# A change to a kernel

A Trainium2 kernel in Tile. Each change is traced through the code before it is run; then its result is given, and at the end why.

## The inputs

From the reference program:

~~~python
kernel_name = 'mk_conv_attn_hybrid_d2_conv_nchw128_12d5b2'
~~~

The reference program's inputs, by name, type and shape:

~~~text
x: float32 [4, 128, 64, 64]
L0_conv_ln_w: float32 [128]
L0_conv_ln_b: float32 [128]
L0_conv_lc_fc1_w: float32 [128, 1, 3, 3]
L0_conv_lc_fc1_b: float32 [128]
L0_conv_lc_ln_w: float32 [128]
L0_conv_lc_ln_b: float32 [128]
L0_conv_lc_fc2_w: float32 [128, 128]
L0_conv_lc_fc2_b: float32 [128]
L0_conv_in_proj_w: float32 [128, 32]
L0_conv_conv1d_w: float32 [64, 4]
L0_conv_conv1d_b: float32 [64]
L0_conv_x_proj_w: float32 [34, 64]
L0_conv_dt_proj_w: float32 [64, 2]
L0_conv_dt_proj_b: float32 [64]
L0_conv_A_log: float32 [64, 16]
L0_conv_D_skip: float32 [64]
L0_conv_out_proj_w: float32 [32, 64]
L0_conv_proj_w: float32 [128, 128]
L0_conv_proj_b: float32 [128]
L0_conv_skip_scale: float32 [1]
L1_attn_W_qkv: float32 [128, 384]
L1_attn_b_qkv: float32 [384]
L1_attn_W_proj: float32 [128, 128]
L1_attn_b_proj: float32 [128]
L1_ffn_router_w: float32 [128, 8]
L1_ffn_router_b: float32 [8]
L1_ffn_expert_w: float32 [8, 128, 128]
L1_ffn_expert_b: float32 [8, 128]
~~~

## The kernel

This version passes the check below. Parts that the changes do not touch are left out, as marked.

~~~python
from collections import deque
from contextlib import ExitStack
import concourse.bass as bass
import concourse.tile as tile
from concourse import mybir
from concourse.masks import make_identity
from concourse._compat import with_exitstack
F32 = mybir.dt.float32
F32R = mybir.dt.float32r
I32 = mybir.dt.int32
AF = mybir.ActivationFunctionType
ALU = mybir.AluOpType
AX = mybir.AxisListType
PSUM = bass.MemoryType.PSUM
P = 128
C = 128
EPS = 1e-5
BLK = 512
NT = BLK // P
IMG = 64
DI = 64
NST = 16
DH = 32
NH = 4
NE = 8
ATT_SCALE = 1.0 / (128.0**0.5)
SCORE_MAX = 50.0
VALUE_MAX = 1e12
@with_exitstack
def conv_mamba_attn_moe_kernel(ctx: ExitStack, tc: tile.TileContext, t: dict):
    nc = tc.nc
    x, out = t["x"], t["out"]
    B, _, L = x.shape
    NB = L // BLK
    NTILE = L // P
    ROWS = BLK // IMG
    const = ctx.enter_context(tc.tile_pool(name="const", bufs=1))
    small = ctx.enter_context(tc.tile_pool(name="small", bufs=4))
    dram = ctx.enter_context(tc.tile_pool(name="dram", bufs=2, space=bass.MemoryType.DRAM))
    tsave = dram.tile([B, P, NTILE * C], F32, name="tsave", bufs=1)
    setup = ExitStack()
    scratch = setup.enter_context(tc.tile_pool(name="scratch", bufs=1))
    def load(name, shape=None, src=None, eng=nc.sync, pool=const):
        src = t[name] if src is None else src
        w = pool.tile(list(shape or src.shape), F32, name=f"w_{name}")
        eng.dma_start(out=w, in_=src)
        return w
    ident = const.tile([P, P], F32, name="ident")
    make_identity(nc, ident)
    ones = const.tile([1, P], F32, name="ones")
    nc.gpsimd.memset(ones, 1.0)
    mhalf = const.tile([P, NT], F32, name="mhalf")
    nc.gpsimd.memset(mhalf, -0.5)
    rev = const.tile([P, NE], F32, name="rev")
# ... lines 55 to 61 left out
    wv, wp, rw, ew, eb8 = (load(k, eng=nc.scalar) for k in ("wv", "wp", "rw", "ew", "eb8"))
# ... lines 63 to 69 left out
    taps = const.tile([P, 9, P], F32, name="taps")
    for k in range(9):
        nc.vector.tensor_scalar_mul(taps[:, k, :], ident, fc1w[:, k : k + 1])
    inxc = const.tile([P, 2, P], F32, name="inxc")
# ... lines 74 to 76 left out
    amat = const.tile([P, NST], F32, name="amat")
    nc.scalar.activation(amat, alog, AF.Exp)
    nc.vector.tensor_scalar_mul(amat, amat, -1.0)
    wdt = const.tile([P, P], F32, name="wdt")
    crow = const.tile([P, C], F32, name="crow")
    general = const.tile([1, 1], I32, name="general")
    with (
        tc.tile_pool(name="bound", bufs=1) as bd,
        tc.tile_pool(name="ps_w", bufs=2, space=PSUM) as ps_w,
    ):
        pw = ps_w.tile([P, P], F32, name="pw")
        nc.tensor.matmul(pw, lhsT=xdt, rhs=dtT, start=True, stop=True)
        nc.vector.tensor_copy(wdt, pw)
        pw = ps_w.tile([P, P], F32, name="pw")
        nc.tensor.matmul(pw[0:1, :], lhsT=bvc, rhs=wp, start=True, stop=True)
        crow1 = bd.tile([1, C], F32, name="crow1")
        nc.vector.tensor_add(crow1, pw[0:1, :], bp)
        pw = ps_w.tile([P, P], F32, name="pw")
        nc.tensor.matmul(pw, lhsT=ones, rhs=crow1, start=True, stop=True)
        nc.vector.tensor_copy(crow, pw)
        sq = bd.tile([P, 2 * NH + 1], F32, name="sq")
        nc.vector.memset(sq, 0.0)
        bsq = bd.tile([DH, 2 * NH], F32, name="bsq")
        for i, (w, bias) in enumerate(((wqn, bqn), (wkn, bkn))):
            for h in range(NH):
                r = slice(DH * h, DH * h + DH)
                pw = ps_w.tile([P, P], F32, name="pw")
                nc.tensor.matmul(pw[0:DH, 0:DH], lhsT=w[:, r], rhs=w[:, r], start=True, stop=True)
                g = bd.tile([DH, DH], F32, name="g", bufs=2)
                nc.vector.tensor_copy(g, pw[0:DH, 0:DH])
                pw = ps_w.tile([P, P], F32, name="pw")
# ... lines 108 to 114 left out
        g = bd.tile([P, C], F32, name="gv")
        nc.vector.tensor_mul(g, wv, wv)
        nc.vector.tensor_reduce(sq[:, 2 * NH : 2 * NH + 1], g, AX.X, ALU.add)
        col1 = bd.tile([P, 1], F32, name="col1")
        nc.vector.memset(col1, 1.0)
        pw = ps_w.tile([P, P], F32, name="pw")
        nc.tensor.matmul(pw[0:1, 0 : 2 * NH + 1], lhsT=col1, rhs=sq, start=True, stop=True)
        norm = bd.tile([1, 2 * NH + 1], F32, name="norm")
        nc.vector.tensor_copy(norm, pw[0:1, 0 : 2 * NH + 1])
        pw = ps_w.tile([P, P], F32, name="pw")
        nc.tensor.matmul(pw[0:1, 0 : 2 * NH], lhsT=col1[0:DH, :], rhs=bsq, start=True, stop=True)
        bnorm = bd.tile([1, 2 * NH], F32, name="bnorm")
        nc.vector.tensor_copy(bnorm, pw[0:1, 0 : 2 * NH])
        power = bd.tile([1, 4 * NH], F32, name="power")
        nc.gpsimd.memset(power[:, 0 : 2 * NH], 0.125)
        nc.gpsimd.memset(power[:, 2 * NH :], 0.5)
        wn = bd.tile([1, 2 * NH], F32, name="wn")
        nc.gpsimd.tensor_tensor(wn, norm[:, 0 : 2 * NH], power[:, 0 : 2 * NH], ALU.pow)
        nc.gpsimd.tensor_tensor(bnorm, bnorm, power[:, 2 * NH :], ALU.pow)
        most = bd.tile([1, 2 * NH], F32, name="most")
        nc.vector.scalar_tensor_tensor(most, wn, 1.001 * float(C) ** 0.5, bnorm, ALU.mult, ALU.add)
        score = bd.tile([1, NH], F32, name="score")
        nc.vector.tensor_mul(score, most[:, 0:NH], most[:, NH:])
        fine = bd.tile([1, NH + 1], F32, name="fine")
# ... lines 139 to 142 left out
        ok = bd.tile([1, 1], F32, name="ok")
# ... lines 144 to 147 left out
    def any_scores(whole, tok):
        wq, wk, bq, bk, bv, bp = (load(k, pool=whole) for k in ("wq", "wk", "bq", "bk", "bv", "bp"))
        def normalised(src, psum):
            st = small.tile([P, NT, 6], F32, name="st")
            mv = small.tile([P, NT, 2], F32, name="mv")
# ... lines 153 to 156 left out
            rs = small.tile([P, NT], F32, name="rs")
            nc.gpsimd.tensor_scalar_add(rs, mv[:, :, 1], EPS)
            nc.gpsimd.tensor_tensor(rs, rs, mhalf, ALU.pow)
            xt = tok.tile([P, NT, C], F32, name="xt")
# ... lines 161 to 165 left out
        def transposed(src, psum):
            ps = psum.tile([P, BLK], F32, tag="work", name="ps_t")
            for j in range(NT):
                nc.tensor.transpose(ps[:, j * P : (j + 1) * P], src[:, j, :], ident)
            return ps
        def summed(ps, terms):
            for i, (lhsT, rhs) in enumerate(terms):
                nc.tensor.matmul(ps, lhsT=lhsT, rhs=rhs, start=i == 0, stop=i == len(terms) - 1)
        def experts(o, t_tok, xf, lg):
            if True:
                with (
                    tc.tile_pool(name="moe", bufs=2) as moe,
                    tc.tile_pool(name="ps_ex", bufs=2, space=PSUM) as ps_ex,
                    tc.tile_pool(name="ps_moe", bufs=2, space=PSUM) as psum,
                ):
                    wide = [P, NTILE, NE]
                    def routed(name, last=NE):
                        return moe.tile([P, NTILE, last], F32, name=name, bufs=1)
# ... lines 184 to 192 left out
                    def largest(src, tag):
                        top, f, pick = routed(f"top{tag}", 1), routed(f"f{tag}", 1), routed(f"pick{tag}")
                        nc.vector.tensor_reduce(top, src, AX.X, ALU.max)
                        nc.vector.tensor_tensor(pick, src, top.to_broadcast(wide), ALU.is_equal)
                        nc.vector.tensor_mul(pick, pick, revb)
                        nc.vector.tensor_reduce(f, pick, AX.X, ALU.max)
                        nc.vector.tensor_tensor(pick, pick, f.to_broadcast(wide), ALU.is_equal)
                        return top, pick
# ... lines 201 to 210 left out
                    for i in range(NB):
                        for j in range(NT):
                            k = NT * i + j
                            ex = ps_ex.tile([P, NE, C], F32, name="ex")
# ... lines 215 to 226 left out
                        ps = psum.tile([P, BLK], F32, tag="work", name="ps_p")
# ... lines 228 to 231 left out
                        prT = moe.tile([NE, BLK], F32, name="prT")
                        nc.scalar.copy(prT, ps[0:NE, :])
                        ps = psum.tile([P, BLK], F32, tag="work", name="ps_f")
# ... lines 235 to 240 left out
                        res = moe.tile([P, BLK], F32, name="res")
                        nc.scalar.copy(res, ps)
                        nc.sync.dma_start(out=o[:, i * BLK : (i + 1) * BLK], in_=res)
        def layer1_any(o, t_tok, xa):
            with ExitStack() as es:
                att = es.enter_context(tc.tile_pool(name="att", bufs=1))
                qT = [att.tile([P, L], F32, name=f"qT{hp}") for hp in range(2)]
                kT = [att.tile([P, L], F32, name=f"kT{hp}") for hp in range(2)]
                v = att.tile([P, NTILE, NH, 2 * DH], F32, name="v")
                nc.gpsimd.memset(v[:, :, :, DH:], 1.0)
                lg = att.tile([P, NTILE, NE], F32, name="lg")
                with tc.tile_pool(name="ps_qkv", bufs=4, space=PSUM) as psum:
                    for i in range(NB):
                        s = slice(i * BLK, (i + 1) * BLK)
                        for hp in range(2):
                            for dst, w, bias in ((qT, wq, bq), (kT, wk, bk)):
                                ps = psum.tile([P, BLK], F32, tag="work", name="ps_qk")
# ... lines 258 to 261 left out
                        ps = psum.tile([P, NT, NH, DH], F32, tag="work", name="ps_v")
# ... lines 263 to 268 left out
                xf = whole.tile([P, L], F32, tag="xcm", name="xf")
                with (
                    tc.tile_pool(name="sm", bufs=2) as sm,
                    tc.tile_pool(name="ps_sc", bufs=3, space=PSUM) as ps_sc,
                    tc.tile_pool(name="ps_av", bufs=1, space=PSUM) as ps_av,
                    tc.tile_pool(name="ps_att", bufs=1, space=PSUM) as psum,
                ):
                    def row_max(qb):
                        mx = sm.tile([P, NH, NT, NB], F32, name="mx")
                        for hp in range(2):
                            for j in range(NT):
                                k = NT * qb + j
                                for kb in range(NB):
                                    sc = ps_sc.tile([P, 2, BLK], F32, tag="sc", name="sc1")
# ... lines 283 to 293 left out
                        neg = sm.tile([P, NH, NT], F32, name="neg")
                        nc.vector.tensor_reduce(neg, mx, AX.X, ALU.max, negate=True)
                        for h in range(NH):
                            r = 64 * (h % 2) + DH
                            ps = psum.tile([P, BLK], F32, tag="work", name="ps_m")
# ... lines 299 to 306 left out
                    def attended(qb, sums):
                        s = slice(qb * BLK, (qb + 1) * BLK)
                        for hp in range(2):
                            av = ps_av.tile([P, BLK], F32, name="av")
                            for k in range(NTILE):
                                sc = ps_sc.tile([P, 2, BLK], F32, tag="sc", name="sc2")
# ... lines 313 to 318 left out
                                pT = sm.tile([P, 2, BLK], F32, name="pT")
# ... lines 320 to 326 left out
                            avs = sm.tile([P, BLK], F32, name=f"avs{hp}")
                            nc.scalar.copy(avs, av)
                            sums.append(avs)
                    def closed(qb, sums):
                        ao = tok.tile([P, NT, NH, DH], F32, name="ao", bufs=1)
                        for j in range(NT):
                            ps = psum.tile([P, NH, 2 * DH], F32, tag="work", name="ps_a")
                            for hp in range(2):
                                nc.tensor.transpose(
                                    ps[:, 2 * hp : 2 * hp + 2, :].rearrange("p h d -> p (h d)"),
                                    sums[hp][:, j * P : (j + 1) * P], ident,
                                )
                            rden = small.tile([P, NH, 1], F32, name="rden")
                            nc.vector.reciprocal(rden, ps[:, :, DH : DH + 1])
                            nc.vector.tensor_mul(
                                ao[:, j], ps[:, :, 0:DH], rden.to_broadcast([P, NH, DH])
                            )
                        aT = sm.tile([P, BLK], F32, name="aT", bufs=1)
                        nc.scalar.copy(aT, transposed(ao.rearrange("p j h d -> p j (h d)"), psum))
                        ps = psum.tile([P, NT, C], F32, tag="work", name="ps_o")
                        for j in range(NT):
                            summed(ps[:, j, :], [(aT[:, j * P : (j + 1) * P], wp), (ones, bp)])
                        tt = t_tok[:, NT * qb : NT * (qb + 1), :]
                        nc.vector.tensor_add(tt, ps, tt)
                        nc.scalar.copy(xf[:, qb * BLK : (qb + 1) * BLK], normalised(tt, psum))
                        ps = psum.tile([P, NT, NE], F32, tag="work", name="ps_r")
                        for j in range(NT):
                            k = NT * qb + j
                            nc.tensor.matmul(
                                ps[:, j, :], lhsT=xf[:, k * P : (k + 1) * P], rhs=rw,
                                start=True, stop=True,
                            )
                        nc.vector.tensor_add(
                            lg[:, NT * qb : NT * (qb + 1), :], ps,
                            rb[:, None, :].to_broadcast([P, NT, NE]),
                        )
# ... lines 363 to 375 left out
    def queued(ins):
        e = ins.ins.engine
        if e in last:
            tc.add_manual_dep(
                ins.ins, last[e],
                mybir.DependencyInfo(mybir.DependencyClass.NoSync, mybir.DependencyReason.DATA),
                reason="order",
            )
        last[e] = ins.ins.name
        return ins
    class Queue:
        def __init__(self, engine):
            self.engine = engine
        def __getattr__(self, name):
            op = getattr(self.engine, name)
            return lambda *args, **kw: queued(op(*args, **kw))
    tensor, vector, scalar, gpsimd, sync = (
        Queue(e) for e in (nc.tensor, nc.vector, nc.scalar, nc.gpsimd, nc.sync)
    )
    def mm(out, lhsT, rhs, start=True, stop=True):
        tensor.matmul(out, lhsT=lhsT, rhs=rhs, start=start, stop=stop)
    def summed(ps, terms):
        for i, (lhsT, rhs) in enumerate(terms):
            mm(ps, lhsT, rhs, i == 0, i == len(terms) - 1)
    outgoing = []
    def send(out, in_):
        outgoing.append((out, in_))
    def flush():
        for o, i in outgoing:
            sync.dma_start(out=o, in_=i)
        outgoing.clear()
    main = ExitStack()
    def pool(name, bufs=1, space=None):
        return main.enter_context(
            tc.tile_pool(name=name, bufs=bufs, **({} if space is None else {"space": space}))
        )
    mix, att, side = pool("mix"), pool("att"), pool("side")
    ps_sc, ps_av, ps_y = pool("ps_sc", 2, PSUM), pool("ps_av", 1, PSUM), pool("ps_y", 1, PSUM)
    ps_work = pool("ps_work", 1, PSUM)
    def work(lane, shape=None):
        return ps_work.tile(shape or [P, BLK], F32, tag=f"work{lane}", name=f"ps_{lane}")
    def tmp(lane, name, shape=None):
        return side.tile(shape or [P, BLK], F32, tag=f"tmp{lane}", name=name, bufs=4)
    def transposed(lane, src):
        ps = work(lane)
        for j in range(NT):
            tensor.transpose(ps[:, j * P : (j + 1) * P], src[:, j, :], ident)
        return ps
    def by_tile(src):
        return src.rearrange("p (j c) -> p j c", c=P)
    def normalised(lane, src):
        st = small.tile([P, NT, 6], F32, name=f"st{lane}")
        mv = small.tile([P, NT, 2], F32, name=f"mv{lane}")
# ... lines 429 to 432 left out
        rs = small.tile([P, NT], F32, name=f"rs{lane}")
        gpsimd.tensor_scalar_add(rs, mv[:, :, 1], EPS)
        gpsimd.tensor_tensor(rs, rs, mhalf, ALU.pow)
        shift = small.tile([P, NT], F32, name=f"shift{lane}")
# ... lines 437 to 448 left out
    group_of, y0_of, xn_of, pairs_of, in_of, gated, kqv = {}, {}, {}, {}, {}, {}, {}
    IMAGE = "p (r w) -> p r w"
    def load_x(src, i, name):
        xs = side.tile([P, BLK], F32, tag="xs", name=name, bufs=4)
        sync.dma_start(out=xs, in_=src[:, i * BLK : (i + 1) * BLK])
        return xs
    def group_norm(b):
        gst = small.tile([P, NB, 6], F32, name="gst", bufs=1)
        ahead = [load_x(x[b], i, "xg") for i in range(2)]
# ... lines 458 to 467 left out
        gmv = small.tile([P, 2], F32, name="gmv", bufs=1)
        vector.bn_aggr(out=gmv, in_=gst)
        ps = work("Y")
        mm(ps[:, 0:1], gmat, gmv[:, 0:1])
        yield
        gm = small.tile([P, 1], F32, name="gm", bufs=2)
        vector.tensor_copy(gm, ps[:, 0:1])
        gd = small.tile([P, 1], F32, name="gd", bufs=1)
        vector.tensor_sub(gd, gmv[:, 0:1], gm)
        gv = small.tile([P, 1], F32, name="gv", bufs=1)
        vector.scalar_tensor_tensor(gv, gd, gd, gmv[:, 1:2], ALU.mult, ALU.add)
        yield
        ps = work("Y")
        mm(ps[:, 0:1], gmat, gv)
        yield
        gr = small.tile([P, 1], F32, name="gr", bufs=2)
# ... lines 484 to 487 left out
    def first_norm(b, i, lane):
# ... lines 489 to 495 left out
        ps = transposed(lane, by_tile(gn))
        yield
        xt = yield from normalised(lane, by_tile(ps))
        ps = transposed(lane, xt).rearrange(IMAGE, w=IMG)
        yield
        y0 = mix.tile([P, ROWS + 2, IMG + 2], F32, name="y0", bufs=4)
# ... lines 502 to 517 left out
    def y0_rows(b, i, dr=1, dc=1):
        return y0_of[b, i][:, dr : dr + ROWS, dc : dc + IMG]
    def conv(b, i):
# ... lines 521 to 523 left out
        def tap(k):
            y0 = y0_rows(b, i, k // 3, k % 3)
            w = fc1w[:, k : k + 1]
            if b == 0:
                mm(hr, taps[:, k, :], y0, k == 0, k == 8)
            elif k == 0:
                vector.tensor_scalar(hr, y0, w, fc1b, ALU.mult, ALU.add)
            else:
                vector.scalar_tensor_tensor(hr, y0, w, hr, ALU.mult, ALU.add)
# ... lines 533 to 543 left out
        ps = transposed("Y", by_tile(cm))
        yield
        xt = yield from normalised("Y", by_tile(ps))
        ps = transposed("Y", xt)
        yield
        g = tmp("Y", "g")
        scalar.activation(g, ps, AF.Gelu, bias=lcb, scale=lcw)
        yield
        ps = work("Y")
# ... lines 553 to 560 left out
        ps = transposed("Y", by_tile(cm))
        yield
        xt = yield from normalised("Y", by_tile(ps))
        ps = transposed("Y", xt)
        yield
        xn = mix.tile([P, 3 + BLK], F32, name="xn", bufs=3)
# ... lines 567 to 572 left out
        pairs = mix.tile([P, 2, 2 + BLK], F32, name="pairs")
# ... lines 574 to 583 left out
    def inputs(b, i, p):
        xn, pairs = xn_of[b, i], pairs_of[b, i]
        r = slice(DI * p, DI * p + DI)
        ps = work("Y")
        summed(ps, [(inxc[:, j, :], pairs[:, p, 2 * j : 2 * j + BLK]) for j in range(2)])
        pz = work("X")
        mm(pz, inz[r, :], xn[r, 3 : 3 + BLK])
        yield
        xin = mix.tile([P, BLK], F32, name="xin", bufs=2)
        scalar.activation(xin, ps, AF.Silu, bias=cb)
        zs = mix.tile([P, BLK], F32, name="zs", bufs=4)
        scalar.activation(zs, pz, AF.Silu)
        yield
        pb = work("X")
        mm(pb[0:DI, :], wbc, xin)
        ps = work("Y")
        mm(ps, wdt, xin)
        yield
        bc = tmp("Y", "bc")[0:DI, :]
        scalar.copy(bc, pb[0:DI, :])
        bcd = dram.tile([2, NST, 2 * BLK], F32, name="bcd", bufs=4)
        send(bcd.rearrange("c n (k q) -> (c n k) q", k=2), bc)
        e = tmp("Y", "e")
        scalar.activation(e, ps, AF.Abs, bias=dtb)
        scalar.activation(e, e, AF.Exp, scale=-1.0)
        ln = tmp("Y", "ln")
        scalar.activation(ln, e, AF.Ln, bias=1.0)
        delta = mix.tile([P, BLK], F32, name="delta", bufs=2)
        scalar.activation(delta, ps, AF.Relu, bias=dtb)
        yield
        yield
        du = mix.tile([P, BLK], F32, name="du", bufs=2)
        lost = du
        gpsimd.tensor_scalar(lost, e, 1.0, -1.0, ALU.add, ALU.add)
        gpsimd.tensor_sub(lost, e, lost)
        gpsimd.tensor_add(ln, ln, lost)
        gpsimd.tensor_add(delta, delta, ln)
        gpsimd.tensor_mul(du, delta, xin)
        in_of[b, i, p] = xin, zs, delta, du, bcd
        yield
        yield
        yield
    states = [mix.tile([P, 2, NST], F32, name=f"state{k}") for k in range(2)]
    def fetched(b, i, p, n):
        bcd = in_of[b, i, p][4]
        w = mix.tile([P, 2, BLK], F32, name="rows", bufs=4)
        sync.dma_start(
            out=w.rearrange("p k q -> p (k q)"),
            in_=bcd[:, n, :][None].to_broadcast([DI, 2, 2 * BLK]),
        )
        return w
    def decayed(b, i, p, n):
        da = mix.tile([P, BLK], F32, name="da", bufs=2)
        scalar.activation(da, in_of[b, i, p][2], AF.Exp, scale=amat[:, n : n + 1])
        return da
    def scan(b, i, p, n, w, da):
        du = in_of[b, i, p][3]
        h = mix.tile([P, BLK], F32, name="h", bufs=3)
        vector.tensor_mul(h, w[:, 0, :], du)
        vector.tensor_tensor_scan(
            out=h, data0=da, data1=h, initial=0.0 if i == 0 else states[b % 2][:, p, n : n + 1],
            op0=ALU.mult, op1=ALU.add,
        )
        hc = mix.tile([P, BLK], F32, name="hc", bufs=6)
        vector.tensor_mul(hc, w[:, 1, :], h)
        return h, hc
    def scanned(b, i, p, y):
        xin, zs, delta, du, bcd = in_of.pop((b, i, p))
        vector.scalar_tensor_tensor(xin, xin, dsk, y, ALU.mult, ALU.add)
        gpsimd.tensor_mul(zs, xin, zs)
        gated[b, i, p] = zs
    vst = side.tile([P, NH, NT, 2 * DH], F32, name="vst")
    gpsimd.memset(vst[:, :, :, DH:], 1.0)
    def closed(b, i):
        if i == 0:
            kqv[b] = [], [], [], dram.tile([P, NTILE * C], F32, name="td")
        kd, qd, vd, td = kqv[b]
        j, u = divmod(i, 2)
        if u == 0:
            kd.append(dram.tile([P, 2, 2 * BLK], F32, name=f"kd{j}"))
            qd.append(dram.tile([P, 2, 2, 2 * BLK], F32, name=f"qd{j}"))
            vd.append(dram.tile([NH, 2, P, NT * 2 * DH], F32, name=f"vd{j}"))
# ... lines 666 to 675 left out
        ps = work("X")
# ... lines 677 to 683 left out
        ps = transposed("X", by_tile(cm))
        yield
        xt = yield from normalised("X", by_tile(ps))
        ps = transposed("X", xt)
        yield
        f = tmp("X", "f")
        scalar.activation(f, ps, AF.Identity, bias=lnb, scale=lnw)
        yield
        ps = work("X", [P, NT, C])
# ... lines 693 to 695 left out
        tt = side.tile([P, NT, C], F32, name="tt")
# ... lines 697 to 702 left out
        ps = transposed("X", xt)
# ... lines 704 to 707 left out
        for d, w, bias in ((kd, wkn, bkn), (qd, wqn, bqn)):
# ... lines 709 to 711 left out
            hi = side.tile([P, BLK], F32R, name="hi", bufs=2)
            scalar.activation(hi, ps, AF.Identity, bias=bias)
            lo = side.tile([P, BLK], F32R, name="lo", bufs=2)
# ... lines 715 to 724 left out
        ps = work("X", [P, NT, NH, DH])
# ... lines 726 to 733 left out
    STEP, PART = 2, 8
    def queries(b, qp, h):
        qs = att.tile([P, 2 * BLK], F32R, name="qs", bufs=2)
        src = kqv[b][1][qp][DH * h : DH * h + DH].rearrange("d a r l -> (d a r) l")
        sync.dma_start(out=qs.bitcast(F32), in_=src)
        return qs
    def keys(b, h, k):
        ks = att.tile([P, PART * P], F32R, name="ks", bufs=3)
        src = kqv[b][0][k][DH * h : DH * h + DH].rearrange("d a l -> (d a) l")
        sync.dma_start(
            out=ks.bitcast(F32), in_=src[:, None, :].to_broadcast([2 * DH, 2, PART * P])
        )
        return ks
    def values(b, h, k):
        v = att.tile([P, PART // NT, NT, 2 * DH], F32, name="v", bufs=3)
        sync.dma_start(
            out=v.rearrange("p i j d -> p i (j d)"),
            in_=kqv[b][2][k][h].rearrange("i p q -> p i q"),
        )
        return v
    RUNS = (
# ... lines 755 to 757 left out
    def quarters_ready(b, *quarters):
        return all(("closed", b, 2 * j + 1) in done for j in quarters)
    def attention(b):
# ... lines 761 to 767 left out
        def load(part, qs=None):
            q, h, k, first, _, more, _ = part
            prev = None
            if qs is None:
                qs = queries(b, q, h)
            if first and more:
                prev = att.tile([P, BLK], F32, name="prev", bufs=2)
                sync.dma_start(out=prev, in_=partial.pop((b, q, h)))
            return qs, keys(b, h, k), values(b, h, k), prev
        ahead = None
        for at, part in enumerate(parts):
# ... lines 779 to 789 left out
            for g in range(0, PART, STEP):
# ... lines 791 to 795 left out
                for j in range(g, g + STEP):
                    sc = ps_sc.tile([P, 2, BLK], F32, name="sc")
# ... lines 798 to 802 left out
                    pT = att.tile([P, 2, BLK], F32, name="pT", bufs=4)
                    scalar.activation(pT, sc, AF.Exp, scale=ATT_SCALE)
                    pTs.append((v[:, j // NT, j % NT, :], pT))
                yield (
                    b, q, h, pTs, first and g == 0, last and g + STEP == PART, prev, final,
                )
    sums, partial, ao_of = [None], {}, {}
    def weighted(group):
        b, q, h, pTs, first, last, prev, final = group
        if first:
            sums[0] = ps_av.tile([P, BLK], F32, name="av")
        av = sums[0]
        for k, (v, pT) in enumerate(pTs):
            for u in range(2):
                mm(
                    av[64 * u : 64 * u + 2 * DH, :], v, pT[:, u, :],
                    first and k == 0, last and k == STEP - 1,
                )
        if last:
            avs = att.tile([P, BLK], F32, name="avs", bufs=2)
            scalar.copy(avs, av)
            if prev is not None:
                gpsimd.tensor_add(avs, avs, prev)
            d = dram.tile([P, BLK], F32, name=f"avd{q}{h}")
            send(d, avs)
            partial[b, q, h] = d
            if final and h == NH - 1:
                lanes["X"].append((("div", b, q), divided(b, q), []))
                for u in range(2):
                    i = 2 * q + u
                    lanes["X"].append((
                        ("out", b, i), lambda lane, b=b, i=i: finished(b, i, lane),
                        [("div", b, q)],
                    ))
    def divided(b, q):
        ao = att.tile([P, 2, NT, NH, DH], F32, name="ao", bufs=2)
        ao_of[b, q] = ao
        def load(h):
            w = att.tile([P, BLK], F32, name="avl", bufs=3)
            sync.dma_start(out=w, in_=partial.pop((b, q, h)))
            return w
        ahead = deque(load(h) for h in range(2))
        yield
        yield
        for h in range(NH):
            now = ahead.popleft()
            if h + 2 < NH:
                ahead.append(load(h + 2))
            ps = transposed("X", by_tile(now))
            yield
            ps = ps.rearrange("p (j u d) -> p u j d", u=2, d=2 * DH)
            rden = small.tile([P, 2, NT, 1], F32, name="rden")
            vector.reciprocal(rden, ps[:, :, :, DH : DH + 1])
            vector.tensor_mul(
                ao[:, :, :, h, :], ps[:, :, :, 0:DH], rden.to_broadcast([P, 2, NT, DH])
            )
            yield
    def finished(b, qb, lane):
        ao = ao_of[b, qb // 2][:, qb % 2]
        td = kqv[b][3]
        s = slice(qb * BLK, (qb + 1) * BLK)
        acc = side.tile([P, NT, C], F32, name="acc", bufs=2)
        sync.dma_start(out=acc.rearrange("p j c -> p (j c)"), in_=td[:, s])
        ps = transposed(lane, ao.rearrange("p j h d -> p j (h d)"))
        yield
        aT = tmp(lane, "aT")
        scalar.copy(aT, ps)
        yield
        ps = work(lane, [P, NT, C])
        for j in range(NT):
            mm(ps[:, j, :], aT[:, j * P : (j + 1) * P], wp)
        yield
        vector.tensor_add(acc, ps, acc)
        xt = yield from normalised(lane, acc)
        ps = transposed(lane, xt)
        yield
        xf = tmp(lane, "xf")
        scalar.copy(xf, ps)
        yield
        ps = work(lane, [P, NT, NE])
        for j in range(NT):
            mm(ps[:, j, :], xf[:, j * P : (j + 1) * P], rw)
        wide = [P, NT, NE]
        def routed(name, n=NE):
            return small.tile([P, NT, n], F32, name=f"{name}{lane}", bufs=1)
        yield
        pr = routed("pr")
        vector.tensor_add(pr, ps, rb[:, None, :].to_broadcast(wide))
        m = routed("m", 1)
        vector.tensor_reduce(m, pr, AX.X, ALU.max)
        vector.tensor_sub(pr, pr, m.to_broadcast(wide))
        yield
        yield
        scalar.activation(pr, pr, AF.Exp)
        yield
        yield
        vector.tensor_reduce(m, pr, AX.X, ALU.add)
        vector.reciprocal(m, m)
        vector.tensor_mul(pr, pr, m.to_broadcast(wide))
        revb = rev[:, None, :].to_broadcast(wide)
        def largest(src, tag):
            top, f, pick = routed(f"top{tag}", 1), routed(f"f{tag}", 1), routed(f"pick{tag}")
            vector.tensor_reduce(top, src, AX.X, ALU.max)
            vector.tensor_tensor(pick, src, top.to_broadcast(wide), ALU.is_equal)
            vector.tensor_mul(pick, pick, revb)
            vector.tensor_reduce(f, pick, AX.X, ALU.max)
            vector.tensor_tensor(pick, pick, f.to_broadcast(wide), ALU.is_equal)
            return top, pick
# ... lines 911 to 914 left out
        vector.tensor_add(pick1, pick1, pick2)
        vector.tensor_mul(pr, pr, pick1)
        vector.tensor_add(top1, top1, top2)
        vector.reciprocal(top1, top1)
        vector.tensor_mul(pr, pr, top1.to_broadcast(wide))
        yield
        ewf = ew.rearrange("p e c -> p (e c)")
        for j in range(NT):
            for u in range(2):
                ps = work(lane, [P, NE // 2, C])
                mm(
                    ps.rearrange("p e c -> p (e c)"), xf[:, j * P : (j + 1) * P],
                    ewf[:, u * BLK : (u + 1) * BLK],
                )
                yield "short"
                for e in range(NE // 2):
                    k = NE // 2 * u + e
                    vector.scalar_tensor_tensor(
                        acc[:, j, :], ps[:, e, :], pr[:, j, k : k + 1], acc[:, j, :],
                        ALU.mult, ALU.add,
                    )
                yield "short" if k < NE - 1 or j < NT - 1 else None
        ps = work(lane)
        for j in range(NT):
            tensor.transpose(ps[0:NE, j * P : (j + 1) * P], pr[:, j, :], ident)
        yield
        prT = tmp(lane, "prT")[0:NE, :]
        scalar.copy(prT, ps[0:NE, :])
        yield
        ps = work(lane)
        mm(ps, eb8, prT, True, False)
        for j in range(NT):
            mm(ps[:, j * P : (j + 1) * P], acc[:, j, :], ident, False, j == NT - 1)
        yield
        res = tmp(lane, "res")
        scalar.copy(res, ps)
        send(out[b][:, s], res)
        yield
        yield
        yield
    lanes, done, running = {"X": deque(), "Y": deque()}, set(), {}
    inside, short = {"X": False, "Y": False}, {"X": False, "Y": False}
    def advance(lane, second):
        if inside[lane] != second:
            return False
        while True:
            if lane not in running:
                tasks = lanes[lane] if lanes[lane] or slot < len(units) else lanes["X"]
                if not tasks or not all(k in done for k in tasks[0][2]):
                    return False
                key, stages, _ = tasks.popleft()
                running[lane] = key, stages(lane) if callable(stages) else stages
            key, stages = running[lane]
            try:
                short[lane] = next(stages) == "short"
                inside[lane] = not second
                return True
            except StopIteration:
                assert not second
                short[lane] = False
                done.add(key)
                del running[lane]
    def until(key):
        while key not in done:
            flush()
            count = len(done)
            moved = [
                advance(*half) for half in (("X", True), ("Y", False), ("Y", True), ("X", False))
            ]
            assert any(moved) or len(done) > count, key
    blocks = [(b, i) for b in range(B) for i in range(NB)]
    def before(k, n):
        return [("closed", *blocks[k - n])] if k >= n else []
    X, Y = lanes["X"], lanes["Y"]
# ... lines 989 to 1007 left out
    left = [None]
    def attention_groups():
        for b in range(B):
            yield from attention(b)
        left.clear()
    groups = attention_groups()
    units = [(b, i, p, n) for b, i in blocks for p in range(2) for n in range(NST)]
    ALONE = NB // 2 * 2 * NST
    rows, decays, old, due = {}, {}, None, deque()
    four, y_of, waiting, slot = None, {}, None, 0
    while slot < len(units) or due or waiting or left or lanes["X"] or running:
        flush()
        for ahead in range(slot if slot == 0 else slot + 3, min(slot + 4, len(units))):
            until(("in", *units[ahead][:3]))
            rows[ahead] = fetched(*units[ahead])
        if old:
            (b, i, p, n), h = old
            if i < NB - 1:
                scalar.copy(states[b % 2][:, p, n : n + 1], h[:, BLK - 1 : BLK])
            old = None
        for ahead in range(slot if slot == 0 else slot + 1, min(slot + 2, len(units))):
            decays[ahead] = decayed(*units[ahead])
        group = next(groups, None)
        taken = short["X"] and advance("X", True)
        if slot < len(units):
            unit = units[slot]
            h, hc = scan(*unit, rows.pop(slot), decays.pop(slot))
            old = unit, h
            b, i, p, n = unit
            if slot < ALONE:
                due.append((slot + 1, unit, hc, n == 0))
            elif n % 4 == 0:
                four = hc
            else:
                gpsimd.tensor_add(four, four, hc)
                if n % 4 == 3:
                    due.append((slot + 2, unit, four, n == 3))
        if not taken:
            advance("X", True)
        task = running.get("Y") or (lanes["Y"][0] if lanes["Y"] else None)
        more = short["X"] and (task is None or task[0][0] != "in") and advance("X", False)
        advance("Y", False)
        while due and due[0][0] <= slot:
            _, unit, term, first = due.popleft()
            b, i, p, n = unit
            if first:
                y_of[b, i, p] = ps_y.tile([P, BLK], F32, name="y")
            mm(y_of[b, i, p], ident, term, first, n == NST - 1)
            if n == NST - 1:
                scanned(b, i, p, y_of.pop((b, i, p)))
                done.add(("scan", b, i, p))
                if p == 1:
                    lanes["X"].appendleft((("closed", b, i), closed(b, i), []))
        advance("Y", True)
        if more:
            advance("X", True)
        if waiting:
            weighted(waiting)
        waiting = group
        advance("X", False)
        slot += 1
    flush()
    main.close()
    with tc.If(nc.values_load(general[0:1, 0:1]) > 0):
        again = ExitStack()
        whole = again.enter_context(tc.tile_pool(name="whole", bufs=1))
        tok = again.enter_context(tc.tile_pool(name="tok", bufs=2))
        layer1_any, anew = any_scores(whole, tok)
        with tc.For_i(0, B, 1) as b:
            t_tok = whole.tile([P, NTILE, C], F32, name="t_tok")
            xa = whole.tile([P, L], F32, tag="xcm", name="xa")
# ... lines 1079 to 1082 left out
            with tc.tile_pool(name="ps_again", bufs=4, space=PSUM) as psum:
# ... lines 1084 to 1092 left out
    def col(a):
        return a.reshape(-1, 1)
    def row(a):
        return a.reshape(1, -1)
    def twice(a):
        return np.repeat(a, 2, axis=0)
# ... lines 1099 to 1147 left out
def kernel(**inputs):
# ... lines 1149 to 1152 left out
    t = {
        k: nc.dram_tensor(f"in_{k}", a.shape, mybir.dt.from_np(a.dtype), kind="ExternalInput").ap()
        for k, a in laid.items()
    }
    t["out"] = nc.dram_tensor("out", laid["x"].shape, F32, kind="ExternalOutput").ap()
# ... lines 1158 to 1162 left out
~~~

## The check

Each version is built for the chip and then run in the instruction-level simulator with its race detector on. The run must end, and the outputs must be finite and agree with the reference within bounds. A version can fail by a data race, a semaphore race, a deadlock, NaN or inf, wrong values, a read of memory that it has not written, or a refusal by the build. The simulator fills memory that was never written with NaN and refuses most reads of bytes that still belong to an earlier tile. Tile gives a tile its slot at its first write; tiles of one tag take their slots in the order in which the code first writes them, while other ready work may be reordered; a deadlock over slots is found when the kernel is built.

## Change 1, to the kernel above

~~~diff
--- before.py
+++ after.py
@@ -446,6 +446,7 @@
             )
         yield
         return xt
+    held = set()
     group_of, y0_of, xn_of, pairs_of, in_of, gated, kqv = {}, {}, {}, {}, {}, {}, {}
     IMAGE = "p (r w) -> p r w"
     def load_x(src, i, name):
@@ -584,6 +585,10 @@
     def inputs(b, i, p):
         xn, pairs = xn_of[b, i], pairs_of[b, i]
         r = slice(DI * p, DI * p + DI)
+        while held:
+            yield
+            yield
+        held.add("in")
         ps = work("Y")
         summed(ps, [(inxc[:, j, :], pairs[:, p, 2 * j : 2 * j + BLK]) for j in range(2)])
         pz = work("X")
@@ -599,6 +604,7 @@
         ps = work("Y")
         mm(ps, wdt, xin)
         yield
+        held.clear()
         bc = tmp("Y", "bc")[0:DI, :]
         scalar.copy(bc, pb[0:DI, :])
         bcd = dram.tile([2, NST, 2 * BLK], F32, name="bcd", bufs=4)
@@ -644,7 +650,7 @@
             out=h, data0=da, data1=h, initial=0.0 if i == 0 else states[b % 2][:, p, n : n + 1],
             op0=ALU.mult, op1=ALU.add,
         )
-        hc = mix.tile([P, BLK], F32, name="hc", bufs=6)
+        hc = mix.tile([P, BLK], F32, name="hc", bufs=5)
         vector.tensor_mul(hc, w[:, 1, :], h)
         return h, hc
     def scanned(b, i, p, y):
@@ -806,7 +812,7 @@
                 yield (
                     b, q, h, pTs, first and g == 0, last and g + STEP == PART, prev, final,
                 )
-    sums, partial, ao_of = [None], {}, {}
+    sums, partial, total, inverse, later = [None], {}, {}, {}, deque()
     def weighted(group):
         b, q, h, pTs, first, last, prev, final = group
         if first:
@@ -823,50 +829,50 @@
             scalar.copy(avs, av)
             if prev is not None:
                 gpsimd.tensor_add(avs, avs, prev)
-            d = dram.tile([P, BLK], F32, name=f"avd{q}{h}")
-            send(d, avs)
-            partial[b, q, h] = d
-            if final and h == NH - 1:
-                lanes["X"].append((("div", b, q), divided(b, q), []))
-                for u in range(2):
-                    i = 2 * q + u
-                    lanes["X"].append((
-                        ("out", b, i), lambda lane, b=b, i=i: finished(b, i, lane),
-                        [("div", b, q)],
-                    ))
-    def divided(b, q):
-        ao = att.tile([P, 2, NT, NH, DH], F32, name="ao", bufs=2)
-        ao_of[b, q] = ao
-        def load(h):
-            w = att.tile([P, BLK], F32, name="avl", bufs=3)
-            sync.dma_start(out=w, in_=partial.pop((b, q, h)))
-            return w
-        ahead = deque(load(h) for h in range(2))
-        yield
-        yield
-        for h in range(NH):
-            now = ahead.popleft()
-            if h + 2 < NH:
-                ahead.append(load(h + 2))
-            ps = transposed("X", by_tile(now))
-            yield
-            ps = ps.rearrange("p (j u d) -> p u j d", u=2, d=2 * DH)
-            rden = small.tile([P, 2, NT, 1], F32, name="rden")
-            vector.reciprocal(rden, ps[:, :, :, DH : DH + 1])
-            vector.tensor_mul(
-                ao[:, :, :, h, :], ps[:, :, :, 0:DH], rden.to_broadcast([P, 2, NT, DH])
+            if not final:
+                partial[b, q, h] = dram.tile([P, BLK], F32, name=f"avd{q}{h}")
+                send(partial[b, q, h], avs)
+                return
+            if h == 0:
+                total[b, q] = dram.tile([2, 2, NH, DH, BLK], F32, name=f"total{q}")
+            d = total[b, q]
+            send(d[:, :, h].rearrange("u k r q -> (u k) r q"), avs)
+            if h == NH - 1:
+                work_left = inverted(b, q)
+                later.extend((slot + n, work_left) for n in (2, 4, 6))
+    def inverted(b, q):
+        den = small.tile([P, 2 * NH * BLK // P], F32, name="den", bufs=1)
+        n = den.shape[1]
+        for u in range(2):
+            sync.dma_start(
+                out=den[DI * u : DI * u + DI, :],
+                in_=total[b, q][u, 1, :, 0].rearrange("h (a n) -> h a n", n=n),
             )
-            yield
+        yield
+        vector.reciprocal(den, den)
+        inverse[b, q] = d = dram.tile([2, NH, BLK], F32, name="inverse")
+        send(d.rearrange("u h (a n) -> (u h a) n", n=n), den)
+        yield
+        for u in range(2):
+            lanes["X"].append((
+                ("out", b, 2 * q + u), lambda lane, i=2 * q + u: finished(b, i, lane), [],
+            ))
+        yield
     def finished(b, qb, lane):
-        ao = ao_of[b, qb // 2][:, qb % 2]
+        q, u = divmod(qb, 2)
         td = kqv[b][3]
         s = slice(qb * BLK, (qb + 1) * BLK)
         acc = side.tile([P, NT, C], F32, name="acc", bufs=2)
+        aT, inv = tmp(lane, "aT"), tmp(lane, "inv")
+        sync.dma_start(out=aT, in_=total[b, q][u, 0].rearrange("h d q -> (h d) q"))
+        sync.dma_start(
+            out=inv, in_=inverse[b, q][u][:, None, :].to_broadcast([NH, DH, BLK])
+        )
         sync.dma_start(out=acc.rearrange("p j c -> p (j c)"), in_=td[:, s])
-        ps = transposed(lane, ao.rearrange("p j h d -> p j (h d)"))
-        yield
-        aT = tmp(lane, "aT")
-        scalar.copy(aT, ps)
+        yield
+        yield
+        yield
+        vector.tensor_mul(aT, aT, inv)
         yield
         ps = work(lane, [P, NT, C])
         for j in range(NT):
@@ -896,9 +902,6 @@
         scalar.activation(pr, pr, AF.Exp)
         yield
         yield
-        vector.tensor_reduce(m, pr, AX.X, ALU.add)
-        vector.reciprocal(m, m)
-        vector.tensor_mul(pr, pr, m.to_broadcast(wide))
         revb = rev[:, None, :].to_broadcast(wide)
         def largest(src, tag):
             top, f, pick = routed(f"top{tag}", 1), routed(f"f{tag}", 1), routed(f"pick{tag}")
@@ -918,34 +921,49 @@
         vector.reciprocal(top1, top1)
         vector.tensor_mul(pr, pr, top1.to_broadcast(wide))
         yield
-        ewf = ew.rearrange("p e c -> p (e c)")
-        for j in range(NT):
-            for u in range(2):
-                ps = work(lane, [P, NE // 2, C])
-                mm(
-                    ps.rearrange("p e c -> p (e c)"), xf[:, j * P : (j + 1) * P],
-                    ewf[:, u * BLK : (u + 1) * BLK],
-                )
-                yield "short"
-                for e in range(NE // 2):
-                    k = NE // 2 * u + e
-                    vector.scalar_tensor_tensor(
-                        acc[:, j, :], ps[:, e, :], pr[:, j, k : k + 1], acc[:, j, :],
-                        ALU.mult, ALU.add,
-                    )
-                yield "short" if k < NE - 1 or j < NT - 1 else None
         ps = work(lane)
         for j in range(NT):
             tensor.transpose(ps[0:NE, j * P : (j + 1) * P], pr[:, j, :], ident)
         yield
         prT = tmp(lane, "prT")[0:NE, :]
         scalar.copy(prT, ps[0:NE, :])
-        yield
+        shares = dram.tile([NE, BLK], F32, name=f"shares{lane}")
+        send(shares, prT)
+        yield
+        while lane == "X" and held:
+            yield
+            yield
+        if lane == "X":
+            held.add("out")
+        def share(e):
+            if lane == "X":
+                w = side.tile([P, 2, BLK], F32, name="share", bufs=3)
+            else:
+                w = mix.tile([P, 2, BLK], F32, tag="rows", name="share", bufs=4)
+            sync.dma_start(
+                out=w.rearrange("p k q -> p (k q)"),
+                in_=shares[e : e + 2].rearrange("e q -> (e q)")[None].to_broadcast([P, 2 * BLK]),
+            )
+            return w
         ps = work(lane)
         mm(ps, eb8, prT, True, False)
         for j in range(NT):
-            mm(ps[:, j * P : (j + 1) * P], acc[:, j, :], ident, False, j == NT - 1)
-        yield
+            mm(ps[:, j * P : (j + 1) * P], acc[:, j, :], ident, False, False)
+        ahead = deque(share(e) for e in (0, 2))
+        yield
+        yield
+        for e in range(0, NE, 2):
+            if e + 4 < NE:
+                ahead.append(share(e + 4))
+            yield
+            w = ahead.popleft()
+            vector.tensor_mul(w, w, xf[:, None, :].to_broadcast([P, 2, BLK]))
+            yield
+            for u in range(2):
+                mm(ps, ew[:, e + u, :], w[:, u, :], False, e + u == NE - 1)
+        yield
+        if lane == "X":
+            held.clear()
         res = tmp(lane, "res")
         scalar.copy(res, ps)
         send(out[b][:, s], res)
@@ -953,7 +971,7 @@
         yield
         yield
     lanes, done, running = {"X": deque(), "Y": deque()}, set(), {}
-    inside, short = {"X": False, "Y": False}, {"X": False, "Y": False}
+    inside = {"X": False, "Y": False}
     def advance(lane, second):
         if inside[lane] != second:
             return False
@@ -966,12 +984,11 @@
                 running[lane] = key, stages(lane) if callable(stages) else stages
             key, stages = running[lane]
             try:
-                short[lane] = next(stages) == "short"
+                next(stages)
                 inside[lane] = not second
                 return True
             except StopIteration:
                 assert not second
-                short[lane] = False
                 done.add(key)
                 del running[lane]
     def until(key):
@@ -1014,8 +1031,8 @@
     units = [(b, i, p, n) for b, i in blocks for p in range(2) for n in range(NST)]
     ALONE = NB // 2 * 2 * NST
     rows, decays, old, due = {}, {}, None, deque()
-    four, y_of, waiting, slot = None, {}, None, 0
-    while slot < len(units) or due or waiting or left or lanes["X"] or running:
+    even, y_of, waiting, slot = None, {}, None, 0
+    while slot < len(units) or due or waiting or left or later or lanes["X"] or running:
         flush()
         for ahead in range(slot if slot == 0 else slot + 3, min(slot + 4, len(units))):
             until(("in", *units[ahead][:3]))
@@ -1028,7 +1045,6 @@
         for ahead in range(slot if slot == 0 else slot + 1, min(slot + 2, len(units))):
             decays[ahead] = decayed(*units[ahead])
         group = next(groups, None)
-        taken = short["X"] and advance("X", True)
         if slot < len(units):
             unit = units[slot]
             h, hc = scan(*unit, rows.pop(slot), decays.pop(slot))
@@ -1036,16 +1052,12 @@
             b, i, p, n = unit
             if slot < ALONE:
                 due.append((slot + 1, unit, hc, n == 0))
-            elif n % 4 == 0:
-                four = hc
+            elif n % 2 == 0:
+                even = hc
             else:
-                gpsimd.tensor_add(four, four, hc)
-                if n % 4 == 3:
-                    due.append((slot + 2, unit, four, n == 3))
-        if not taken:
-            advance("X", True)
-        task = running.get("Y") or (lanes["Y"][0] if lanes["Y"] else None)
-        more = short["X"] and (task is None or task[0][0] != "in") and advance("X", False)
+                gpsimd.tensor_add(even, even, hc)
+                due.append((slot + 2, unit, even, n == 1))
+        advance("X", True)
         advance("Y", False)
         while due and due[0][0] <= slot:
             _, unit, term, first = due.popleft()
@@ -1059,12 +1071,12 @@
                 if p == 1:
                     lanes["X"].appendleft((("closed", b, i), closed(b, i), []))
         advance("Y", True)
-        if more:
-            advance("X", True)
         if waiting:
             weighted(waiting)
         waiting = group
         advance("X", False)
+        while later and later[0][0] <= slot:
+            next(later.popleft()[1])
         slot += 1
     flush()
     main.close()
~~~

### Trace

1. Hunks in order.
 - `held = set()`: a Python flag.
 - `inputs`: waits in pairs of yields while `held`, sets "in", and clears it before the last read of `pb`. Touches PSUM tags workX and workY.
 - `scan`: `hc` bufs 6 to 5.
 - `weighted`: final parts go to DRAM tile `total{q}` [2,2,NH,DH,BLK]. `divided` is replaced by `inverted`, with SBUF `den` [128,32] and DRAM `inverse` [2,4,512].
 - `finished`, head: loads `aT`, `inv` and `acc`, then multiplies.
 - `finished`, softmax: the sum, reciprocal and scaling are dropped.
 - `finished`, experts: the token-major loop is replaced by DRAM tile `shares{lane}`, SBUF tiles `share`, and one long accumulation in `work(lane)`.
 - Scheduler: "short" is removed, quads of `hc` become pairs, and `later` is added.

2. Layout of `total`. `avs` row 64u+r holds values for r in 0..31 and denominators for r in 32..63. `d[:, :, h].rearrange("u k r q -> (u k) r q")` is [4,32,512], so row 64u+32k+r goes to [u,k,h,r]. The merge (u k) is uniform: u steps 2·NH·DH·BLK and k steps NH·DH·BLK. Element counts match at 65536. The `keys` load already pairs a 2-D tile with a 3-D source. `total[u,0]` viewed "(h d) q" is channel-major, which is the layout of the old `aT`. The layout is right.

3. Layout of `inverse`. `den[64u : 64u+64]` takes [4,16,32] from `[u,1,:,0]`, so partition 64u+16h+a holds queries 32a..32a+31. The send view "(u h a) n" is 128 by 32 with the same order. The broadcast `[:, None, :]` to [4,32,512] fills row 32h+d with head h. Correct.

4. Are the `total` and `inverse` reads emitted after their writes, given that `send` only appends to `outgoing`? Suppose the last head's `send(d..., avs)` happens in slot s. `flush()` opens slot s+1, and the first `next` of `inverted` comes at the end of slot s+2. The reciprocal and `send(d.rearrange...)` fall in slot s+4 and are flushed in s+5. The "out" tasks are appended in s+6. `inverted` has three yields and gets three `next` calls. Both reads follow their writes.

5. Dropped softmax scaling. `pr` becomes exp(l−max). Both `pr` and `top1 + top2` lose the same factor if the picks come from `pr` (lines 911 to 914 are left out). `vector.tensor_mul(pr, pr, top1...)` after the reciprocal then cancels it. Nothing wrong in the printed lines.

6. Expert algebra. The old product is xf-columns as lhsT against `ew` in [c_in, e, c_out], scaled per token. The new one is `mm(ps, ew[:, e + u, :], w[:, u, :], ...)` with w = share·xf in [c_in, tokens], giving [c_out, tokens]. `share(e)` covers e and e+1 for e = 0, 2, 4, 6. The start flag is set only by the `eb8` matmul over the full 512 columns, so later ones add. Stop is set at e+u = 7. The PSUM skill page's rule of one `first_mm` per group is kept. `vector.tensor_mul(w, w, xf...)` has SBUF operands only, all starting at partition 0, so it is legal.

7. PSUM hold. workX has one buffer. `finished` on X keeps `ps` over several slots while `inputs` on Y also asks for `work("X")`. While X holds "out", `while held:` keeps `inputs` yielding. While "in" is set, X yields instead. Both loops yield in pairs, so the parity of `inside` is kept. `until` advances both lanes, so neither waits for ever. The flag closes this one.

8. Parity of the stages in `finished`, needed for emission order. `assert not second` at StopIteration requires an even number of yields in total. Counting yields after the stage that transposes `pr` (call it stage t):
 - one to the `prT` stage;
 - one after `send(shares, prT)`;
 - two after `ahead = deque(...)`;
 - eight in the loop, 4 trips of 2;
 - one after the loop;
 - three at the end.

 That makes 16. The old tail was 6 from the same stage, also even, after an even 16 in the old expert loop. The head went from 2 yields to 4. The passing code satisfied the assertion, so t is even whatever `normalised` yields.

9. Where an even stage runs. `inside["X"]` starts False, so stage 0 runs only in `advance("X", False)`, and every even stage does too. Odd stages run in `advance("X", True)`. Let stage t run at the end of slot s:
 - slot s+1 opens with `flush()`;
 - stage t+1 runs in `advance("X", True)`: `scalar.copy(prT, ...)` and `send(shares, prT)`, where the write only enters `outgoing`;
 - `advance("Y", False)`, the due matmuls, `advance("Y", True)` and `weighted` follow, none of which calls `flush()`;
 - stage t+2 runs in `advance("X", False)` of the same slot s+1 and executes `ahead = deque(share(e) for e in (0, 2))`.

10. What does that emit? `share(0)` and `share(2)` call `sync.dma_start` at once, with `in_=shares[e : e + 2]...`. The DMA that writes this `shares` is still in `outgoing` and is emitted only by the `flush()` opening slot s+2. So the reads are traced first, against a tile with no writer. Dependencies follow program order, so no read-after-write edge can hold the read back. The `queued` chain also fixes the later write behind the read on the sync queue.

11. Can something save it? If "in" is in `held` at stage t+2, X yields twice and stage t+4 falls one slot later, after a flush. That needs `inputs` to be between its first and last held stage at exactly that moment, for every block. After `slot` reaches `len(units)` no `inputs` remain, and the last image's blocks still run on X, so there the loop never delays. Inside `until` the order is again `flush`, X True, Y False, Y True, X False, with no flush in between. On lane Y the send is in Y True and the read in the next slot's Y False, after a flush, so only X is broken.

12. Scheduler pairs. For slots from ALONE on, `even` at n=0 and `hc` at n=1 are added, due at slot+2, with first = (n == 1). At n=15, `n == NST - 1` closes the group. Five `hc` buffers cover a pair waiting two slots: at slot n+2 the live tiles are n−1, n, n+1 and n+2, which is four. It holds.

13. `inverse` has one tag, in the DRAM pool `dram` with `bufs=2`. `attention` and RUNS are left out, so the spacing of its writes cannot be formed. It remains only a doubt.

14. Weighing. The certain fault is the `share` read of `shares` on lane X before its flushed write is emitted. It exists on every schedule for the last blocks. The tile's bytes are unwritten at the read, so a read of never-written memory is the expected report. NaN is one of its other possible faces. The doubt of step 13 ranks below it.

Verdict before the run: it reads memory that it has not written, or goes out of bounds (chance of passing: 8 in 100).

### Result

The version produced NaN or inf.

~~~text
NonfiniteError: sharesX_9628 has 131072 nan elements, 100%
~~~

## Trying a fix

Step 10 found it: `sharesX` is the tile `shares{lane}` on lane X. The 131072 NaN elements are the 128 by 1024 values that one `share` read broadcasts. The write must be traced first; issuing it at its own stage does that and keeps every yield.

~~~diff
--- before.py
+++ after.py
@@ -929,5 +929,5 @@
         scalar.copy(prT, ps[0:NE, :])
         shares = dram.tile([NE, BLK], F32, name=f"shares{lane}")
-        send(shares, prT)
+        sync.dma_start(out=shares, in_=prT)
         yield
         while lane == "X" and held:
~~~

The write of `shares` is now traced right after `scalar.copy(prT, ...)` and before either lane's reads, so those reads wait for it. Stage counts, parity, slot counts and space are unchanged. The write waits on the sync queue only for work traced earlier, so a new deadlock is unlikely. The remaining risk is a second fault hidden by the NaN: the long PSUM hold, or values resting on the left-out routing lines. Chance of passing: 85 in 100.

The patched version passed the check.

By the code the write of `shares`, traced at its own stage, precedes the reads on both lanes, and the run agrees with that; the patched version was not run on a chip. The patch cures the fault. It gives up the deferral through `send`, so the sync queue may stand behind the `prT` copy sooner. Delaying the first reads until after the next `flush()` would be another place. No hunk of the change was tested alone.

## Why change 1 failed

A read depends only on writes already emitted; the rule comes from Tile's tracking in program order. Before the change `prT` went from SBUF straight into the `eb8` matmul, and the experts took their weights from `pr`, so no deferred write stood between.

A chip would be harmed too: the emitted program reads DRAM before this block's shares are written, so it would weight the experts with leftover bytes (not run).

The trace in hindsight. Steps 9 and 10 decided it, and step 11 rightly clears lane Y. Step 11 is too broad in "the last image's blocks still run on X": once `slot` has reached `len(units)`, `else lanes["X"]` lets lane Y take such blocks too when its own queue is empty. The fault stands for those that run on X.

Step 12 is false in "the live tiles are n−1, n, n+1 and n+2, which is four": tile n is last read by `gpsimd.tensor_add(even, even, hc)` in slot n, so three are live within a span of four; five buffers still suffice.

Step 14 expected a report of never-written memory and named NaN only as one of the other possible faces; the message is NaN, from the same read.

The yield count of 16 in step 8 recounts correctly. Steps 5 and 13 rested partly on left-out lines. The patched version keeps both places unchanged, so its run shows no failure from the dropped softmax scaling or the `inverse` tile.

To carry over. When a change routes data through DRAM with a deferred `send`, place both the write and each immediate `dma_start` read in the slot's call order, for each lane and stage parity, and confirm that a `flush()` falls between them, or issue the write at once.
